# A change to a kernel

A Trainium2 kernel in raw Bass. Each change is traced through the code before it is run; then its result is given, and at the end why.

## The inputs

The reference program's inputs, by name, type and shape:

~~~text
x: float32 [2, 1024, 256]
ctx_1024: float32 [2, 77, 256]
L0_attn_Wq: float32 [256, 256]
L0_attn_bq: float32 [256]
L0_attn_Wk: float32 [256, 256]
L0_attn_bk: float32 [256]
L0_attn_Wv: float32 [256, 256]
L0_attn_bv: float32 [256]
L0_attn_q_scale: float32 [16]
L0_attn_q_bias: float32 [16]
L0_attn_k_scale: float32 [16]
L0_attn_k_bias: float32 [16]
L0_attn_v_scale: float32 [16]
L0_attn_v_bias: float32 [16]
L0_attn_Wo: float32 [256, 256]
L0_attn_bo: float32 [256]
L0_xattn_Wq: float32 [256, 256]
L0_xattn_bq: float32 [256]
L0_xattn_Wk: float32 [256, 256]
L0_xattn_bk: float32 [256]
L0_xattn_Wv: float32 [256, 256]
L0_xattn_bv: float32 [256]
L0_xattn_Wo: float32 [256, 256]
L0_xattn_bo: float32 [256]
L0_ffn_router_w: float32 [8, 256]
L0_ffn_router_b: float32 [8]
L0_ffn_expert_w: float32 [8, 256, 256]
L0_ffn_expert_b: float32 [8, 256]
L1_attn_qkv_w: float32 [256, 768]
L1_attn_qkv_b: float32 [768]
L1_attn_out_w: float32 [256, 256]
L1_attn_out_b: float32 [256]
L1_xattn_Wq: float32 [256, 256]
L1_xattn_bq: float32 [256]
L1_xattn_Wk: float32 [256, 256]
L1_xattn_bk: float32 [256]
L1_xattn_Wv: float32 [256, 256]
L1_xattn_bv: float32 [256]
L1_xattn_gamma: float32 [256]
L1_xattn_beta: float32 [256]
L1_ffn_Wr: float32 [256, 8]
L1_ffn_br: float32 [8]
L1_ffn_W1: float32 [8, 256, 1024]
L1_ffn_b1: float32 [8, 1024]
L1_ffn_W2: float32 [8, 1024, 256]
L1_ffn_b2: float32 [8, 256]
~~~

## The kernel

This version passes the check below. Parts that the changes do not touch are left out, as marked.

~~~python
from contextlib import ExitStack
import concourse.bass as bass
from concourse import mybir
F32 = mybir.dt.float32
BF16 = mybir.dt.bfloat16
I32 = mybir.dt.int32
U32 = mybir.dt.uint32
ALU = mybir.AluOpType
ACT = mybir.ActivationFunctionType
AX = mybir.AxisListType
P = 128
B, S, D = 2, 1024, 256
KD = D // P
NH, HD = 16, 16
T = B * S // P
TB = T // B
C = 77
E, F = 8, 1024
KF = F // P
BANK = 512
G = 4
NG = NH // G
NU = B * NG
SLOT = 32
# ... lines 25 to 32 left out
SCALE = HD ** -0.5
TOPK = 32
LOWEST = -3.0e38
# ... lines 36 to 42 left out
    def f32(self, n):
        a = self.at
        self.at += n
        assert self.at <= self.size, (self.at, self.size)
        return self.arena[:, a:a + n]
    def bf16(self, n):
        return self.f32((n + 1) // 2).bitcast(BF16)
def fills(causal):
    out = []
    for i in range(TB):
        keys = (i + 1) * P if causal else S
        for k in range(0, keys, BANK):
            out.append((i, k // BANK, min(BANK, keys - k)))
    return out
def build(nc, a, out):
# ... lines 58 to 64 stand in the diff
            return sems[name]
        SIZE = 53200
        arena = ctx.enter_context(nc.sbuf_tensor("arena", [P, SIZE], F32))
        PS = ctx.enter_context(nc.psum_tensor("banks", [P, 8, BANK], F32))
        R = Region(arena, SIZE)
        def scratch(name, shape, dt=F32):
            return nc.dram_tensor(name, shape, dt, kind="Internal").ap()
        parts_dram = [scratch(f"parts{l}", [2, NPART, B * D, S], BF16) for l in range(2)]
        v_dram = [scratch(f"v{l}", [NU, P, TB, G * SLOT]) for l in range(2)]
        o_dram = [scratch(f"o{l}", [B * D, S]) for l in range(2)]
# ... lines 75 to 80 left out
        hT = R.f32(KD * B * S).rearrange("p (k n) -> p k n", k=KD)
        ident = R.f32(P)
# ... lines 83 to 90 left out
        std = R.f32(T)
        rstd = R.f32(T)
# ... lines 93 to 99 stand in the diff
        b_out = [R.f32(D) for _ in range(2)]
        b_qk1 = R.f32(4)
        ln_scale = R.f32(3 * HD).rearrange("p (s d) -> p s d", s=3)
        ln_bias = R.f32(3 * HD).rearrange("p (s d) -> p s d", s=3)
        cmean = R.f32(9 * NH)
        xb_out = R.f32(D)
        gamma, beta = R.f32(D), R.f32(D)
        xq_b = [R.f32(KD) for _ in range(2)]
# ... lines 108 to 120 stand in the diff
                        ("L0_xattn_Wq", 0), ("L1_xattn_Wq", 1), ("L0_xattn_Wo", 0)]
# ... lines 122 to 128 stand in the diff
            ZW = 2048
            zero_tile = R.f32(ZW)
            tmp = R.f32(P)
            @block.sync
            def _(sp):
                def load(dst, src, name):
                    sp.dma_start(dst, src).then_inc(sem(name), 16)
                for b in range(B):
                    for t in range(0, TB, 4):
                        load(x[:, b * TB + t:b * TB + t + 4, :],
# ... lines 139 to 166 left out
                for l in range(2):
                    rows = xs_dram[l].rearrange("(p r) d -> p (r d)", p=P)
                    for n0 in range(0, NS * D, ZW):
                        w = min(ZW, NS * D - n0)
                        sp.dma_start(rows[:, n0:n0 + w], zero_tile[:, 0:w]).then_inc(sem("xs_clear"), 16)
            @block.gpsimd
            def _(pool):
                pool.memset(zero_tile, 0.0).then_inc(sem("zeroed"), 1)
                pool.memset(tmp, 0.0).then_inc(sem("const"), 1)
# ... lines 176 to 185 stand in the diff
                          allow_small_or_imprecise_dtypes=True).then_inc(sem("const"), 1)
                pool.wait_ge(sem("const"), 10)
                pool.affine_select(out=ident, in_=tmp, compare_op=ALU.not_equal, fill=1.0, base=0,
                                   pattern=[[-1, P]], channel_multiplier=1).then_inc(sem("const"), 1)
                pool.affine_select(out=hmask, in_=hmask, compare_op=ALU.is_ge, fill=0.0, base=0,
                                   pattern=[[-HD, 8]], channel_multiplier=1).then_inc(sem("const"), 1)
                pool.affine_select(out=upper, in_=onesb, compare_op=ALU.is_gt, fill=0.0, base=0,
                                   pattern=[[1, P]], channel_multiplier=-1).then_inc(sem("const"), 1)
                pool.affine_select(out=future, in_=tmp, compare_op=ALU.is_ge, fill=MASKED, base=0,
# ... lines 195 to 206 stand in the diff
            @block.vector
            def _(dve):
                dve.wait_ge(sem("w0_in"), W0_IN)
                flat = w_qkv[0].rearrange("p k (h d) -> p (k h) d", d=HD)
                dve.tensor_reduce(cmean, flat, AX.X, ALU.add).then_inc(sem("centre"), 1)
                dve.wait_ge(sem("centre"), 1)
                dve.tensor_scalar(cmean, cmean, 1.0 / HD, None, ALU.mult).then_inc(sem("centre"), 1)
                dve.wait_ge(sem("centre"), 2)
                dve.tensor_tensor(flat, flat, cmean.unsqueeze(2).to_broadcast([P, 9 * NH, HD]),
                                  ALU.subtract).then_inc(sem("centre"), 1)
            @block.tensor
            def _(pe):
                pe.wait_ge(sem("const"), CONST)
                pe.wait_ge(sem("xw_in"), XW_IN)
                for n in range(len(xw_names)):
                    if n >= 2:
                        pe.wait_ge(sem("xwT"), n - 1)
# ... lines 224 to 234 left out
                pe.wait_ge(sem("xwT"), len(xw_names))
# ... lines 236 to 256 left out
            def _(dve):
                dve.wait_ge(sem("const"), CONST)
                for n in range(len(xw_names)):
                    dve.wait_ge(sem("xwT_ps"), n + 1)
                    src = PS[:, n % 2, 0:KD * D].rearrange("p (k n) -> p k n", k=KD)
                    if n < 4:
                        dve.tensor_copy(xw_t[n], src).then_inc(sem("xwT"), 1)
# ... lines 264 to 270 stand in the diff
                for l in range(2):
                    for half in range(KD):
                        dve.wait_ge(sem("kt_ps"), n + 1)
                        if n:
                            dve.wait_ge(sem("kblk"), n * B)
                        dve.tensor_scalar(kt_raw[:, 0, :], PS[:, 3 + n % 2, 0:B * C], xk_b[l][:, half:half + 1], None,
                                          ALU.add).then_inc(sem("kt"), 1)
# ... lines 278 to 280 left out
                                              hmask.unsqueeze(2).to_broadcast([P, 8, C]), ALU.mult).then_inc(sem("kblk"), 1)
                        n += 1
                n = 0
                for l in range(2):
                    for b in range(B):
                        dve.wait_ge(sem("vx_ps"), n + 1)
                        if n:
                            dve.wait_ge(sem("xv"), n)
                        dst = xv[l][0:C, b, :, 0:HD]
                        dve.tensor_tensor(vx_raw[0:C], PS[0:C, 5 + n % 2, 0:D], xv_b[l][0:C], ALU.add).then_inc(sem("vx"), 1)
                        dve.wait_ge(sem("vx"), n + 1)
                        if l == 1:
                            dve.tensor_tensor(vx_mask[0:C], vx_raw[0:C], vx_raw[0:C], ALU.is_equal).then_inc(sem("vxm"), 1)
                            dve.wait_ge(sem("vxm"), b + 1)
                            dve.copy_predicated(dst, vx_mask[0:C].rearrange("p (h d) -> p h d", h=NH),
                                                vx_raw[0:C].rearrange("p (h d) -> p h d", h=NH)).then_inc(sem("xv"), 1)
                        else:
# ... lines 298 to 313 stand in the diff
                dve.wait_ge(sem(x_sem), x_val)
                for t in range(T):
# ... lines 316 to 320 left out
                dve.tensor_scalar(std, mv[:, :, 1], LN_EPS, None, ALU.add).then_inc(sem(s + "_var"), 1)
# ... lines 322 to 326 left out
                                      ALU.mult).then_inc(sem(s + "_h"), 1)
            @block.scalar
            def _(act):
                act.wait_ge(sem(s + "_var"), 1)
                act.activation(std, std, ACT.Sqrt).then_inc(sem(s + "_std"), 1)
                for t in range(T):
                    act.wait_ge(sem(s + "_tr"), t + 1)
                    act.copy(hT[:, :, t * P:(t + 1) * P],
                             PS[:, 6 + t % 2, 0:KD * P].rearrange("p (k n) -> p k n", k=KD)).then_inc(sem(s + "_hT"), 1)
            @block.tensor
            def _(pe):
                pe.wait_ge(sem("const"), CONST)
                for t in range(T):
                    pe.wait_ge(sem(s + "_h"), t + 1)
                    if t >= 2:
                        pe.wait_ge(sem(s + "_hT"), t - 1)
                    for k in range(KD):
                        mm = pe.transpose(PS[:, 6 + t % 2, k * P:(k + 1) * P], h[:, t, k * P:(k + 1) * P], ident)
                    mm.then_inc(sem(s + "_tr"), 1)
        def add_bias(block, s, bias, wsem, wval):
            @block.gpsimd
            def _(pool):
                pool.wait_ge(sem(s + "_h"), T)
                pool.wait_ge(sem(wsem), wval)
                pool.tensor_tensor(x, x, bias.unsqueeze(1).to_broadcast([P, T, D]), ALU.add).then_inc(sem(s + "_xb"), 1)
        def split_chunks(s, R_parts, u_bufs, source, dest):
            def act_part(act, i):
                if i < 16:
                    ps, bias, ready, val = source(i)
                    act.wait_ge(sem(ready), val)
                    if i >= 3:
# ... lines 358 to 364 stand in the diff
                    act.activation(dest(i - 1, 1), src, ACT.Identity).then_inc(sem(s + "_s2"), 1)
            def pool_part(pool, i):
                if i < 16:
                    pool.wait_ge(sem(s + "_s1"), i + 1)
                    pool.tensor_tensor(u_bufs[i % 3], u_bufs[i % 3], dest(i, 0), ALU.subtract).then_inc(sem(s + "_r1"), 1)
                if i >= 1 and i - 1 < 16:
                    pool.wait_ge(sem(s + "_s2"), i)
                    pool.wait_ge(sem(s + "_r1"), i)
                    pool.tensor_tensor(dest(i - 1, 2), u_bufs[(i - 1) % 3], dest(i - 1, 1), ALU.subtract).then_inc(sem(s + "_s3"), 1)
# ... lines 374 to 376 left out
            sp.wait_ge(sem(s + "_s1"), 8 * (b + 1))
# ... lines 378 to 383 left out
        def qkv0(block):
# ... lines 385 to 395 left out
            def dest(i, n):
                return parts[i // TB][:, n, :, (i % TB) * P:(i % TB + 1) * P]
# ... lines 398 to 414 left out
                        pe.wait_ge(sem(s + "_n"), t + 1)
                        if t >= 2:
                            pe.wait_ge(sem(s + "_s1"), t - 1)
# ... lines 418 to 442 left out
                        dve.reciprocal(ss[t % 4], ss[t % 4]).then_inc(sem(s + "_rs"), 1)
            @block.scalar
            def _(act):
                for i in range(T):
                    act.wait_ge(sem(s + "_var"), i + 1)
                    act.activation(ss[i % 4], ss[i % 4], ACT.Sqrt).then_inc(sem(s + "_std"), 1)
                    if i >= 4:
                        act_split(act, i - 4)
                for i in range(T - 4, T + 1):
                    act_split(act, i)
# ... lines 453 to 459 left out
                    pool.wait_ge(sem(s + "_rs"), t + 1)
# ... lines 461 to 466 left out
                                       ALU.add).then_inc(sem(s + "_n"), 1)
# ... lines 468 to 484 left out
            def _(sp):
                for t in range(T):
                    sp.wait_ge(sem(s + "_v"), t + 1)
                    b = t // TB
                    sp.dma_start(v_dram[0][b * NG:(b + 1) * NG, :, t % TB, :].rearrange("g p n -> p g n"),
                                 vt[t % 2].rearrange("p (g j) s -> p g (j s)", g=NG)).then_inc(sem(f"{s}_vst{t % 2}"), 16)
                    if t == TB + 5:
                        store_parts(sp, s, 0, 0, parts)
                store_parts(sp, s, 0, 1, parts)
        def qkv1(block):
# ... lines 495 to 499 left out
            def where(i):
                b, m, half = i // 8, (i % 8) // 2, i % 2
                return b, m, half
            def source(i):
                b, m, half = where(i)
                return PS[:, 4 + i % 2, :], b_qk1[:, m:m + 1], s + "_ps", i + 1
            def dest(i, n):
                b, m, half = where(i)
                return parts[b][:, n, m, half * BANK:(half + 1) * BANK]
# ... lines 509 to 511 left out
                pe.wait_ge(sem("w_in"), W_IN)
# ... lines 513 to 516 left out
                        pe.wait_ge(sem(s + "_s1"), i - 1)
# ... lines 518 to 529 left out
            def _(act):
                act.wait_ge(sem("w_in"), W_IN)
                for i in range(17):
                    act_split(act, i)
            @block.gpsimd
            def _(pool):
                pool.wait_ge(sem("e0_x"), T)
                for v in vt:
                    pool.memset(v[:, :, HD:SLOT], 1.0).then_inc(sem(s + "_vpad"), 1)
                for i in range(17):
                    pool_split(pool, i)
            @block.vector
            def _(dve):
                dve.wait_ge(sem("w_in"), W_IN)
# ... lines 544 to 553 left out
            def _(sp):
                for t in range(T):
                    sp.wait_ge(sem(s + "_v"), t + 1)
                    b = t // TB
                    sp.dma_start(v_dram[1][b * NG:(b + 1) * NG, :, t % TB, :].rearrange("g p n -> p g n"),
                                 vt[t % 2].rearrange("p (g j) s -> p g (j s)", g=NG)).then_inc(sem(f"{s}_vst{t % 2}"), 16)
                for b in range(B):
                    store_parts(sp, s, 1, b, parts)
        def attention(block, l, causal):
# ... lines 563 to 659 left out
            def pv(pe, u, r, kt):
# ... lines 661 to 664 left out
                for bank in range(2):
                    c0, c1 = max(lo, bank * BANK), (bank + 1) * BANK
# ... lines 667 to 675 left out
                pe.wait_ge(sem("const"), CONST)
# ... lines 677 to 706 left out
            def _(act):
                def unit(u):
                    for st in range(STEPS):
# ... lines 710 to 716 left out
                        act.activation(prob[st % PR][:, lo:S], score[st % 2][:, lo:S], ACT.Exp,
                                       scale=SCALE).then_inc(sem(s + "_exp"), 1)
# ... lines 719 to 722 left out
            def _(dve):
# ... lines 724 to 731 left out
                def maxima(u):
                    for f in range(NF):
                        j, i, kb, w = unit_fills[f]
# ... lines 735 to 761 left out
        def project(block, l):
            s, at, lns = f"p{l}", f"a{l}", ("ln0", "ln3")[l]
# ... lines 764 to 772 left out
                sp.dma_start(OT, o_dram[l].rearrange("(c p) t -> p c t", p=P)).then_inc(sem(s + "_ot"), 16)
# ... lines 774 to 785 left out
                dve.wait_ge(sem(s + "_ot"), 16)
# ... lines 787 to 791 left out
                    dve.wait_ge(sem(s + "_y"), t + 1)
                    dve.tensor_tensor(x[:, t, :], x[:, t, :], PS[:, t % 2, 0:D], ALU.add).then_inc(sem(s + "_x"), 1)
            @block.tensor
            def _(pe):
                for t in range(T):
# ... lines 797 to 800 left out
                    if t == 0:
                        pe.wait_ge(sem("w_in"), W_IN)
                    for k in range(KD):
                        mm = pe.matmul(PS[:, t % 2, 0:D], OT[:, b * KD + k, (t % TB) * P:(t % TB + 1) * P],
                                       w_out[l][:, k, :], start=(k == 0), stop=(k == KD - 1))
                    mm.then_inc(sem(s + "_y"), 1)
# ... lines 807 to 1002 stand in the diff
                                     z_dram[b].rearrange("h t p d -> (h t p d)").rearrange("(t p d) -> p t d", t=TB, p=P)
                                     ).then_inc(sem(f"{s}_z{b}"), 16)
                @block.vector
                def _(dve):
                    for b in range(B):
                        dve.wait_ge(sem(f"{s}_z{b}"), 16)
                        for t in range(b * TB, (b + 1) * TB):
                            dve.tensor_tensor(h[:, t, :], h[:, t, :], z[:, t, :], ALU.add).then_inc(sem(s + "_hz"), 1)
# ... lines 1011 to 1028 left out
                def _(act):
                    act.wait_ge(sem(s + "_var2"), 1)
                    act.activation(std, std, ACT.Sqrt).then_inc(sem(s + "_std2"), 1)
                @block.gpsimd
                def _(pool):
                    for t in range(T):
                        pool.wait_ge(sem(s + "_n2"), t + 1)
                        pool.tensor_tensor(h[:, t, :], h[:, t, :], gamma, ALU.mult).then_inc(sem(s + "_g2"), 1)
                        pool.wait_ge(sem(s + "_g2"), t + 1)
                        pool.tensor_tensor(h[:, t, :], h[:, t, :], beta, ALU.add).then_inc(sem(s + "_gb"), 1)
        def moe(block, l, free_sem, free_val):
            s, lns = f"e{l}", ("ln2", "ln5")[l]
# ... lines 1041 to 1140 left out
                def _(act):
                    for e in range(E):
                        act.wait_ge(sem(s + "_wep"), e + 1)
                        act.copy(WeT[:, e * KD * D:(e + 1) * KD * D], PS[:, 4 + e % 2, :]).then_inc(sem(s + "_weT"), 1)
            @block.scalar
            def _(act):
                act.wait_ge(sem(s + "_ld"), 1)
                act.activation(tb, ta, ACT.Exp).then_inc(sem(s + "_le"), 1)
# ... lines 1149 to 1221 left out
            def _(pool):
                pool.wait_ge(sem(s + "_pos"), 1)
                pool.wait_ge(sem("xs_clear"), 16 * 2 * -(-NS * D // 2048))
                pool.wait_ge(sem(lns + "_h"), T)
                for t in range(T):
                    pool.indirect_dma_start(
                        out=xs_dram[l], out_offset=bass.IndirectOffsetOnAxis(ap=posi[:, t:t + 1], axis=0),
# ... lines 1229 to 1231 left out
                for t in range(T):
                    if t >= NY:
                        pool.wait_ge(sem(s + "_x"), t - NY + 1)
# ... lines 1235 to 1243 stand in the diff
                with eng.Fori(1, NS // 2) as i:
                    body(eng, i * 2, 0, 2, i)
                    body(eng, i * 2 + 1, 1, 3, i)
                body(eng, NS - 1, 0, 2, NS // 2)
# ... lines 1248 to 1267 left out
            def _(pe):
# ... lines 1269 to 1274 left out
                def body(pe, st, r, used, n):
# ... lines 1276 to 1284 left out
                    if not big:
                        if used > 1:
                            pe.wait_ge(sem(s + "_yb"), st - 1)
                        ps = PS[:, 2 + r, 0:D]
                        for k in range(KD):
                            pe.matmul(ps, xsT[r][:, k, :], WeT[:, bass.ds(e * (KD * D) + k * D, D)], start=(k == 0), stop=False)
                        pe.matmul(ps, onesb[0:NPART, :], b1[:, bass.ds(e * D, D)], start=False, stop=True).then_inc(sem(s + "_y"), 1)
# ... lines 1292 to 1294 left out
                    for half in range(2):
                        ps = PS[:, 2 + half, :]
# ... lines 1297 to 1310 left out
                    ps = PS[:, 6, 0:D]
                    for k in range(KF):
                        pe.matmul(ps, h1T[0][:, k, :], W2[:, bass.ds(e * (KF * D) + k * D, D)], start=(k == 0), stop=False)
                    pe.matmul(ps, onesb[0:NPART, :], b2[:, bass.ds(e * D, D)], start=False, stop=True).then_inc(sem(s + "_y"), 1)
                tiles(pe, body)
            @block.scalar
            def _(act):
                def body(act, st, r, used, n):
# ... lines 1319 to 1323 left out
                    act.wait_ge(sem(s + "_y"), st + 1)
# ... lines 1325 to 1329 left out
            def _(dve):
                if big:
                    def body(dve, st, r, used, n):
                        dve.wait_ge(sem(s + "_h1tp"), st + 1)
                        dve.tensor_copy(h1T[0].rearrange("p (a k) n -> p a (k n)", a=2), PS[:, 4:6, :]).then_inc(sem(s + "_h1T"), 1)
                    tiles(dve, body)
                for t in range(T):
                    dve.wait_ge(sem(f"{s}_yg{t % NY}"), 16 * (t // NY + 1))
                    dve.scalar_tensor_tensor(out=x[:, t, :], in0=yg[t % NY], scalar=gate[:, t:t + 1], in1=x[:, t, :],
                                             op0=ALU.mult, op1=ALU.add).then_inc(sem(s + "_x"), 1)
# ... lines 1340 to 1364 left out
            def _(sp):
                for t in range(T):
                    sp.wait_ge(sem("e1_x"), t + 1)
                    sp.dma_start(out[t // TB, (t % TB) * P:(t % TB + 1) * P, :], x[:, t, :]).then_inc(sem("out"), 16)
                sp.wait_ge(sem("out"), 16 * T)
# ... lines 1370 to 1384 left out
~~~

## The check

Each version is built for the chip and then run in the instruction-level simulator with its race detector on. The run must end, and the outputs must be finite and agree with the reference within bounds. A version can fail by a data race, a semaphore race, a deadlock, NaN or inf, wrong values, a read of memory that it has not written, or a refusal by the build. The simulator fills memory that was never written with NaN and refuses most reads of bytes that still belong to an earlier tile.

## Change 1, to the kernel above

~~~diff
--- before.py
+++ after.py
@@ -58,7 +58,7 @@
     ctx = ExitStack()
     with ctx:
         sems = {}
-        KEPT = ("const", "w_in", "xw_in", "kblk", "xv", "xwo", "xs_clear", "x_in", "out", "e0_x")
+        KEPT = ("const", "w_in", "xw_in", "kblk", "xv", "xs_clear", "x_in", "out", "e0_x")
         def sem(name):
             if name not in sems:
                 sems[name] = nc.alloc_semaphore(name)
@@ -93,7 +93,6 @@
         count = R.f32(32)
         order = R.f32(E)
         hmask = R.f32(8)
-        pick = R.f32(NG * D).rearrange("p (g n) -> p g n", g=NG)
         base_mark = R.at
         w_qkv = [R.f32(3 * 3 * D).rearrange("p (k n) -> p k n", k=3) for _ in range(2)]
         w_out = [R.f32(KD * D).rearrange("p (k n) -> p k n", k=KD) for _ in range(2)]
@@ -108,13 +107,13 @@
         xk_b = [R.f32(KD) for _ in range(2)]
         xv_b = [R.f32(D) for _ in range(2)]
         xwqT = [R.f32(KD * D).rearrange("p (k n) -> p k n", k=KD) for _ in range(2)]
-        xwo = R.f32(NG * D).rearrange("p (g n) -> p g n", g=NG)
+        xwo = R.f32(KD * D).rearrange("p (k n) -> p k n", k=KD)
         ctxT = R.f32(KD * B * C).rearrange("p (k n) -> p k n", k=KD)
         kblk = [R.f32(B * KD * 8 * C).rearrange("p (b k j c) -> p b k j c", b=B, k=KD, j=8) for _ in range(2)]
         xv = [R.f32(B * NH * SLOT).rearrange("p (b h s) -> p b h s", b=B, h=NH) for _ in range(2)]
         work_mark = R.at
         W0_IN, XW_IN, W_IN = 16 * 12, 16 * (8 + 2 * 5), 16 * 13
-        CONST = 33
+        CONST = 17
         def prepare(block):
             R.at = work_mark
             xw_names = [("L0_xattn_Wk", 0), ("L0_xattn_Wv", 0), ("L1_xattn_Wk", 1), ("L1_xattn_Wv", 1),
@@ -122,7 +121,6 @@
             xw_raw = [R.f32(KD * D).rearrange("p (k n) -> p k n", k=KD) for _ in xw_names]
             xw_t = [R.f32(KD * D).rearrange("p (k n) -> p k n", k=KD) for _ in range(4)]
             ctx_raw = R.f32(B * D).rearrange("p (b d) -> p b d", b=B)
-            ctx_wo = R.f32(KD * D).rearrange("p (k n) -> p k n", k=KD)
             kt_raw = R.f32(KD * B * C).rearrange("p (k n) -> p k n", k=KD)
             vx_raw = R.f32(D)
             vx_mask = R.f32(D).bitcast(I32)
@@ -176,10 +174,9 @@
                 pool.memset(onesf, 1.0).then_inc(sem("const"), 1)
                 pool.memset(onesb, 1.0).then_inc(sem("const"), 1)
                 pool.memset(hmask, 1.0).then_inc(sem("const"), 1)
-                pool.memset(pick.rearrange("p g n -> p (g n)"), 0.0).then_inc(sem("const"), 1)
-                pool.memset(xwo.rearrange("p g n -> p (g n)"), 0.0).then_inc(sem("const"), 1)
                 for l in range(2):
-                    pool.memset(xv[l].rearrange("p b h s -> p (b h s)"), 0.0).then_inc(sem("const"), 1)
+                    pool.memset(xv[l][:, :, :, 0:HD], 0.0).then_inc(sem("const"), 1)
+                    pool.memset(xv[l][:, :, :, HD:SLOT], 1.0).then_inc(sem("const"), 1)
                 pool.iota(count, pattern=[[1, 32]], base=0, channel_multiplier=0,
                           allow_small_or_imprecise_dtypes=True).then_inc(sem("const"), 1)
                 pool.iota(order, pattern=[[-1, E]], base=E, channel_multiplier=0,
@@ -195,12 +192,7 @@
                                    pattern=[[-1, P]], channel_multiplier=1).then_inc(sem("const"), 1)
                 pool.affine_select(out=futureT, in_=tmp, compare_op=ALU.is_ge, fill=MASKED, base=0,
                                    pattern=[[1, P]], channel_multiplier=-1).then_inc(sem("const"), 1)
-                for j in range(G):
-                    for g in range(NG):
-                        blk = pick[:, g, (g * G + j) * HD:(g * G + j + 1) * HD]
-                        pool.affine_select(out=blk, in_=blk, compare_op=ALU.not_equal, fill=1.0, base=-SLOT * j,
-                                           pattern=[[-1, HD]], channel_multiplier=1).then_inc(sem("const"), 1)
-                pool.wait_ge(sem("const"), 15 + 16)
+                pool.wait_ge(sem("const"), 15)
                 pool.affine_select(out=hmask, in_=hmask, compare_op=ALU.is_ge, fill=0.0, base=HD - 1,
                                    pattern=[[HD, 8]], channel_multiplier=-1).then_inc(sem("const"), 1)
                 pool.tensor_copy(identb, ident).then_inc(sem("const"), 1)
@@ -264,7 +256,7 @@
                     elif n < 6:
                         dve.tensor_copy(xwqT[n - 4], src).then_inc(sem("xwT"), 1)
                     else:
-                        dve.tensor_copy(ctx_wo, src).then_inc(sem("xwT"), 1)
+                        dve.tensor_copy(xwo, src).then_inc(sem("xwT"), 1)
                 dve.wait_ge(sem("ctxT_ps"), 1)
                 dve.tensor_copy(ctxT, PS[:, 2, 0:KD * B * C].rearrange("p (k n) -> p k n", k=KD)).then_inc(sem("ctxT"), 1)
                 n = 0
@@ -298,16 +290,6 @@
                             dve.tensor_copy(dst, vx_raw[0:C].rearrange("p (h d) -> p h d", h=NH)).then_inc(sem("xv"), 1)
                         n += 1
                 dve.wait_ge(sem("xv"), 2 * B)
-            wo_rows = scratch("wo_rows", [D, D])
-            @block.sync
-            def _(sp):
-                sp.wait_ge(sem("xwT"), len(xw_names))
-                sp.dma_start(wo_rows.rearrange("(k p) n -> p k n", p=P), ctx_wo).then_inc(sem("wo_st"), 16)
-                sp.wait_ge(sem("wo_st"), 16)
-                sp.wait_ge(sem("const"), CONST)
-                for j in range(G):
-                    src = wo_rows.rearrange("(g j d) n -> j d g n", g=NG, j=G)
-                    sp.dma_start(xwo[SLOT * j:SLOT * j + HD], src[j]).then_inc(sem("xwo"), 16)
         def ln(block, s, x_sem, x_val, transposed=True):
             @block.vector
             def _(dve):
@@ -358,7 +340,7 @@
                         act.wait_ge(sem(s + "_s3"), i - 2)
                     kw = {} if bias is None else {"bias": bias}
                     act.activation(u_bufs[i % 3], ps, ACT.Identity, **kw).then_inc(sem(s + "_u"), 1)
-                    act.activation(dest(i, 0), ps if not isinstance(ps, tuple) else ps[0], ACT.Identity, **kw).then_inc(sem(s + "_s1"), 1)
+                    act.activation(dest(i, 0), ps, ACT.Identity, **kw).then_inc(sem(s + "_s1"), 1)
                 if i >= 1 and i - 1 < 16:
                     act.wait_ge(sem(s + "_r1"), i)
                     src = u_bufs[(i - 1) % 3]
@@ -807,196 +789,257 @@
         def cross(block, l, top):
             s, lns = f"x{l}", ("ln1", "ln4")[l]
             R.at = work_mark
-            HC = 4 * C
-            cell = R.f32(1)
+            cell = R.f32(2 * 10).rearrange("p (r n) -> p r n", r=2)
             qt = [R.f32(KD * P).rearrange("p (k n) -> p k n", k=KD) for _ in range(2)]
             sc = [R.f32(NH * C).rearrange("p (h c) -> p h c", h=NH) for _ in range(2)]
-            left = [R.f32(NH * C).rearrange("p (h c) -> p h c", h=NH) for _ in range(2)]
             ex = [R.f32(NH * C).rearrange("p (h c) -> p h c", h=NH) for _ in range(2)]
+            left = [R.f32(NH * C).rearrange("p (h c) -> p h c", h=NH) for _ in range(2)] if top else None
             m8 = [R.f32(NH * 8 * 4).rearrange("p (r h e) -> p r h e", r=4, h=NH) for _ in range(2)]
             rs = [R.f32(NH) for _ in range(2)]
             wT = [R.f32(NH * P).rearrange("p (h n) -> p h n", h=NH) for _ in range(2)]
             ot = [R.f32(NG * P).rearrange("p (g n) -> p g n", g=NG) for _ in range(2)]
-            wo = xwo if l == 0 else pick
+            cx = [R.f32(D) for _ in range(2)]
+            ct = [R.f32(KD * P).rearrange("p (k n) -> p k n", k=KD) for _ in range(2)]
             if l == 1:
                 z_dram = scratch("z", [B, NH, TB, P, HD])
-                zb = [R.f32(D) for _ in range(2)]
                 z = R.f32(T * D).rearrange("p (t d) -> p t d", t=T)
-            WITH = 1 if top else 0
+            GROUPS = ((0, 6, 0, 0), (6, 2, 1, 0), (8, 4, 1, 2 * C), (12, 4, 2, 0))
+            OUTS = ((0, 0, 2, 6 * C), (12 * C, 2, 1, 4 * C))
+            QB, WB, OB, TB7 = 3, 4, 6, 7
+            NLAG = 2 if top else 3
+            def late(v):
+                return not isinstance(v, int) or v > 0
+            def inside(t):
+                return not isinstance(t, int) or 0 <= t < T
             def each(body):
-                def run(eng, b):
-                    if b == 0:
-                        body(eng, 0, 0, 0, 0, 0)
-                        body(eng, 0, 1, 1, 1, 0)
-                        with eng.Fori(1, TB // 2) as i:
-                            body(eng, 0, i * 2, 0, 2, i)
-                            body(eng, 0, i * 2 + 1, 1, 3, i)
-                    else:
-                        with eng.Fori(TB // 2, TB) as i:
-                            body(eng, 1, i * 2, 0, 2, i)
-                            body(eng, 1, i * 2 + 1, 1, 3, i)
+                def run(eng):
+                    for t in range(-1, 4):
+                        body(eng, t, t % 2)
+                    with eng.Fori(2, 7) as i:
+                        body(eng, i * 2, 0)
+                        body(eng, i * 2 + 1, 1)
+                    for t in range(14, T + 3):
+                        body(eng, t, t % 2)
                 return run
-            def cols(t):
-                return slice(t * P, (t + 1) * P) if isinstance(t, int) else bass.ds(t * P, P)
-            def pe_front(pe, b, t, r, used):
-                if used:
-                    pe.wait_ge(sem(s + "_y"), t)
-                    if used > 0:
-                        pe.wait_ge(sem(s + "_xd"), t)
-                for half in range(KD):
-                    for k in range(KD):
-                        mm = pe.matmul(PS[:, 6, half * P:(half + 1) * P], xwqT[l][:, k, half * P:(half + 1) * P],
-                                       hT[:, k, cols(t)], start=(k == 0), stop=(k == KD - 1))
-                mm.then_inc(sem(s + "_q"), 1)
-                pe.wait_ge(sem(s + "_qt"), t * KD + KD)
-                if used:
-                    pe.wait_ge(sem(s + "_scout"), t)
-                for c in range(4):
-                    kb = kblk[l][:, b, c // 2, (c % 2) * 4:(c % 2) * 4 + 4, :]
-                    mm = pe.matmul(PS[:, c, 0:HC], qt[r][:, c // 2, :], kb.rearrange("p j c -> p (j c)"),
-                                   start=True, stop=True)
-                mm.then_inc(sem(s + "_s"), 1)
-            def pe_back(pe, b, t, r, used):
-                pe.wait_ge(sem(s + "_w"), t + 1)
-                for c in range(4):
-                    if used or c >= 2:
-                        pe.wait_ge(sem(s + "_wt"), t * 4 + c - 1)
-                    for j in range(4):
-                        mm = pe.transpose(PS[0:C, 4 + c % 2, j * P:(j + 1) * P], ex[r][:, c * 4 + j, :], ident)
-                    mm.then_inc(sem(s + "_wtp"), 1)
-                pe.wait_ge(sem(s + "_wt"), t * 4 + 4)
-                if used:
-                    pe.wait_ge(sem(s + "_ot"), t)
-                for g in range(NG):
-                    for j in range(G):
-                        mm = pe.matmul(PS[SLOT * j:SLOT * (j + 1), 7, g * P:(g + 1) * P], xv[l][0:C, b, g * G + j, :],
-                                       wT[r][0:C, g * G + j, :], start=True, stop=True)
-                mm.then_inc(sem(s + "_op"), 1)
-                pe.wait_ge(sem(s + "_ot"), t + 1)
-                for g in range(NG):
-                    mm = pe.matmul(PS[:, 6, 0:D], ot[r][:, g, :], wo[:, g, :], start=(g == 0), stop=(g == NG - 1))
-                mm.then_inc(sem(s + "_y"), 1)
             @block.tensor
             def _(pe):
                 pe.wait_ge(sem(lns + "_hT"), T)
                 pe.wait_ge(sem("kblk"), 4 * B)
                 pe.wait_ge(sem("xv"), 2 * B)
-                pe.wait_ge(sem("xwo"), 16 * G)
-                def body(eng, b, t, r, used, n):
-                    pe_front(eng, b, t, r, used)
-                    pe_back(eng, b, t, r, used)
-                run = each(body)
-                for b in range(B):
-                    run(pe, b)
+                def query(t, r):
+                    if late(t - 4) and l == 0:
+                        pe.wait_ge(sem(s + "_xd"), t - 4)
+                    if late(t):
+                        pe.wait_ge(sem(s + "_qt"), t * KD)
+                    for half in range(KD):
+                        for k in range(KD):
+                            mm = pe.matmul(PS[:, QB, half * P:(half + 1) * P], xwqT[l][:, k, half * P:(half + 1) * P],
+                                           hT[:, k, t * P:(t + 1) * P], start=(k == 0), stop=(k == KD - 1))
+                    mm.then_inc(sem(s + "_q"), 1)
+                def scores(t, r, b):
+                    pe.wait_ge(sem(s + "_qt"), t * KD + KD)
+                    if late(t):
+                        pe.wait_ge(sem(s + "_scout"), t * 2)
+                    for h0, hn, bank, col in GROUPS:
+                        kb = kblk[l][:, b, h0 // 8, h0 % 8:h0 % 8 + hn, :]
+                        mm = pe.matmul(PS[:, bank, col:col + hn * C], qt[r][:, h0 // 8, :],
+                                       kb.rearrange("p j c -> p (j c)"), start=True, stop=True)
+                    mm.then_inc(sem(s + "_s"), 1)
+                def turn_weights(t, r, c):
+                    if c == 0:
+                        pe.wait_ge(sem(s + "_w"), t + 1)
+                    if late(t * 4 + c - 1):
+                        pe.wait_ge(sem(s + "_wt"), t * 4 + c - 1)
+                    for j in range(4):
+                        mm = pe.transpose(PS[0:C, WB + c % 2, j * P:(j + 1) * P], ex[r][:, c * 4 + j, :], ident)
+                    mm.then_inc(sem(s + "_wtp"), 1)
+                def context(t, r, b):
+                    pe.wait_ge(sem(s + "_wt"), t * 4 + 4)
+                    if late(t):
+                        pe.wait_ge(sem(s + "_ot"), t)
+                    for g in range(NG):
+                        for j in range(G):
+                            mm = pe.matmul(PS[SLOT * j:SLOT * (j + 1), OB, g * P:(g + 1) * P], xv[l][0:C, b, g * G + j, :],
+                                           wT[r][0:C, g * G + j, :], start=True, stop=True)
+                    mm.then_inc(sem(s + "_op"), 1)
+                def turn_context(t, r):
+                    pe.wait_ge(sem(s + "_ot"), t + 1)
+                    if late(t):
+                        pe.wait_ge(sem(s + "_n"), t)
+                    for g in range(NG):
+                        mm = pe.transpose(PS[:, TB7, g * P:(g + 1) * P], ot[r][:, g, :], ident)
+                    mm.then_inc(sem(s + "_otp"), 1)
+                def output(t, r):
+                    pe.wait_ge(sem(s + "_n"), t + 1)
+                    if late(min(t + 5, T) * KD):
+                        pe.wait_ge(sem(s + "_qt"), min(t + 5, T) * KD)
+                    for k in range(KD):
+                        mm = pe.transpose(PS[:, QB, k * P:(k + 1) * P], cx[r][:, k * P:(k + 1) * P], ident)
+                    mm.then_inc(sem(s + "_ctp"), 1)
+                    pe.wait_ge(sem(s + "_ct"), t + 1)
+                    for k in range(KD):
+                        mm = pe.matmul(PS[:, QB, D:2 * D], ct[r][:, k, :], xwo[:, k, :], start=(k == 0), stop=(k == KD - 1))
+                    mm.then_inc(sem(s + "_y"), 1)
+                for t in range(-1, T + 3):
+                    r, o = t % 2, (t + 1) % 2
+                    if inside(t + 1):
+                        query(t + 1, o)
+                    if inside(t - 1):
+                        turn_weights(t - 1, o, 0)
+                        turn_weights(t - 1, o, 1)
+                    if inside(t + 1):
+                        scores(t + 1, o, (t + 1) // TB)
+                    if inside(t - 1):
+                        turn_weights(t - 1, o, 2)
+                        turn_weights(t - 1, o, 3)
+                        context(t - 1, o, (t - 1) // TB)
+                    if inside(t - 2):
+                        turn_context(t - 2, r)
+                    if inside(t - 3) and l == 0:
+                        output(t - 3, o)
             @block.scalar
             def _(act):
-                def body(act, b, t, r, used, n):
+                def queries(t, r):
                     act.wait_ge(sem(s + "_q"), t + 1)
                     for half in range(KD):
-                        act.activation(qt[r][:, half, :], PS[:, 6, half * P:(half + 1) * P], ACT.Identity,
+                        act.activation(qt[r][:, half, :], PS[:, QB, half * P:(half + 1) * P], ACT.Identity,
                                        bias=xq_b[l][:, half:half + 1]).then_inc(sem(s + "_qt"), 1)
-                    if top:
-                        act.wait_ge(sem(s + "_s"), t + 1)
-                        if used > 1:
-                            act.wait_ge(sem(s + "_d"), t - 1)
-                            act.wait_ge(sem(s + "_topped"), (t - 1) * NH)
-                        act.copy(sc[r].rearrange("p (c j) k -> p c (j k)", c=4), PS[:, 0:4, 0:HC]).then_inc(sem(s + "_scout"), 1)
-                    act.wait_ge(sem(s + "_d"), t + 1)
-                    act.activation(ex[r], ex[r], ACT.Exp, scale=SCALE if top else 1.0).then_inc(sem(s + "_e"), 1)
-                    for c in range(4):
-                        act.wait_ge(sem(s + "_wtp"), t * 4 + c + 1)
-                        act.copy(wT[r][0:C, c * 4:c * 4 + 4, :], PS[0:C, 4 + c % 2, :].rearrange("p (j n) -> p j n", j=4)
-                                 ).then_inc(sem(s + "_wt"), 1)
-                run = each(body)
-                for b in range(B):
-                    run(act, b)
+                def copy_weights(t, r, c):
+                    act.wait_ge(sem(s + "_wtp"), t * 4 + c + 1)
+                    if late(t - 1):
+                        act.wait_ge(sem(s + "_op"), t - 1)
+                    act.copy(wT[r][0:C, c * 4:c * 4 + 4, :], PS[0:C, WB + c % 2, :].rearrange("p (j n) -> p j n", j=4)
+                             ).then_inc(sem(s + "_wt"), 1)
+                def body(act, t, r):
+                    o = 1 - r
+                    if top and inside(t - 1):
+                        act.wait_ge(sem(s + "_d2"), t)
+                        act.activation(left[o], left[o], ACT.Exp, scale=SCALE).then_inc(sem(s + "_e2"), 1)
+                    if inside(t + 1):
+                        queries(t + 1, o)
+                    if inside(t - 1):
+                        copy_weights(t - 1, o, 0)
+                        copy_weights(t - 1, o, 1)
+                    if top and inside(t + 1):
+                        act.wait_ge(sem(s + "_s"), t + 2)
+                        if late(t):
+                            act.wait_ge(sem(s + "_d"), t)
+                            act.wait_ge(sem(s + "_k0"), t * NH)
+                        for c0, bank, nb, w in OUTS:
+                            act.copy(sc[o].rearrange("p h c -> p (h c)")[:, c0:c0 + nb * w].rearrange("p (a n) -> p a n", a=nb),
+                                     PS[:, bank:bank + nb, 0:w]).then_inc(sem(s + "_scout"), 1)
+                    if inside(t - 1):
+                        copy_weights(t - 1, o, 2)
+                        copy_weights(t - 1, o, 3)
+                    if inside(t):
+                        act.wait_ge(sem(s + "_d"), t + 1)
+                        act.activation(ex[r], ex[r], ACT.Exp, scale=SCALE if top else 1.0).then_inc(sem(s + "_e"), 1)
+                    if inside(t - 1):
+                        act.wait_ge(sem(s + "_op"), t)
+                        if late(t - 2):
+                            act.wait_ge(sem(s + "_otp"), t - 2)
+                        act.copy(ot[o], PS[:, OB, :].rearrange("p (g n) -> p g n", g=NG)).then_inc(sem(s + "_ot"), 1)
+                    if l == 0 and inside(t - 3):
+                        act.wait_ge(sem(s + "_ctp"), t - 2)
+                        if late(t - 4):
+                            act.wait_ge(sem(s + "_y"), t - 4)
+                        act.copy(ct[o], PS[:, QB, 0:D].rearrange("p (k n) -> p k n", k=KD)).then_inc(sem(s + "_ct"), 1)
+                each(body)(act)
             @block.gpsimd
             def _(pool):
-                def body(pool, b, t, r, used, n):
-                    pool.wait_ge(sem(s + "_m"), (t + 1) * (NH if top else 1))
-                    if top:
-                        pool.wait_ge(sem(s + "_scout"), t + 1)
-                    if used > 1:
-                        pool.wait_ge(sem(s + "_wtp"), (t - 1) * 4)
-                    src = m8[r][:, 0, :, 0:1]
-                    pool.tensor_tensor(ex[r], sc[r], src.to_broadcast([P, NH, C]), ALU.subtract).then_inc(sem(s + "_d"), 1)
-                    if top:
-                        pool.wait_ge(sem(s + "_rs"), t + 1)
-                        pool.tensor_tensor(ex[r], ex[r], rs[r].unsqueeze(2).to_broadcast([P, NH, C]), ALU.mult).then_inc(sem(s + "_w"), 1)
-                run = each(body)
-                for b in range(B):
-                    run(pool, b)
+                def less_max(dst, src, r):
+                    return pool.tensor_tensor(dst, src, m8[r][:, 0, :, 0:1].to_broadcast([P, NH, C]), ALU.subtract)
+                def body(pool, t, r):
+                    o = 1 - r
+                    if top and inside(t - 1):
+                        pool.wait_ge(sem(s + "_topped"), t * NH)
+                        less_max(left[o], left[o], o).then_inc(sem(s + "_d2"), 1)
+                        pool.wait_ge(sem(s + "_e2"), t)
+                        pool.wait_ge(sem(s + "_e"), t)
+                        pool.tensor_tensor(ex[o], ex[o], left[o], ALU.subtract).then_inc(sem(s + "_w"), 1)
+                    if inside(t):
+                        pool.wait_ge(sem(s + "_m"), (t + 1) * (NH if top else 1))
+                        if late(t - 1):
+                            pool.wait_ge(sem(s + "_wtp"), (t - 1) * 4)
+                        less_max(ex[r], sc[r], r).then_inc(sem(s + "_d"), 1)
+                each(body)(pool)
             @block.vector
             def _(dve):
                 if l == 0:
                     dve.wait_ge(sem("ln1_xb"), 1)
-                def back(dve, t, r, used, n):
-                    dve.wait_ge(sem(s + "_op"), t + 1)
-                    dve.tensor_copy(ot[r], PS[:, 7, :].rearrange("p (g n) -> p g n", g=NG)).then_inc(sem(s + "_ot"), 1)
-                    dve.wait_ge(sem(s + "_y"), t + 1)
-                    if l == 0:
-                        row = x[:, t, :] if isinstance(t, int) else x[:, bass.ds(t, 1), :].rearrange("p a d -> p (a d)")
-                        dve.tensor_tensor(row, row, PS[:, 6, 0:D], ALU.add).then_inc(sem(s + "_xd"), 1)
-                    else:
-                        if used > 1:
-                            dve.wait_ge(sem(f"{s}_zst{r}"), 16 * n)
-                        dve.tensor_copy(zb[r], PS[:, 6, 0:D]).then_inc(sem(s + "_xd"), 1)
-                def body(dve, b, t, r, used, n):
+                else:
+                    dve.wait_ge(sem(lns + "_h"), T)
+                def largest(t, r):
                     hn = t * NH
-                    if top:
-                        dve.wait_ge(sem(s + "_scout"), t + 1)
-                        if used > 1:
-                            dve.wait_ge(sem(s + "_d"), t - 1)
-                        dve.memset(cell, 0.0)
-                        for k in range(4):
-                            if k:
-                                dve.wait_ge(sem(f"{s}_k{k - 1}"), hn + NH)
-                                dve.memset(cell, 0.0)
-                            for hd in range(NH):
-                                src = (sc if k == 0 else left)[r][:, hd, :]
-                                dve.max(m8[r][:, k, hd, :], src).then_inc(sem(s + "_m" if k == 0 else f"{s}_m{k}"), 1)
-                            dve.wait_ge(sem(s + "_m" if k == 0 else f"{s}_m{k}"), hn + NH)
-                            dve.memset(cell, 0.0)
-                            for hd in range(NH):
-                                src = (sc if k == 0 else left)[r][:, hd, :]
-                                dve.match_replace(out=left[r][:, hd, :], in_to_replace=m8[r][:, k, hd, :], in_values=src,
-                                                  imm_value=LOWEST).then_inc(sem(f"{s}_k{k}" if k < 3 else s + "_topped"), 1)
-                        dve.wait_ge(sem(s + "_topped"), hn + NH)
-                        dve.wait_ge(sem(s + "_e"), t + 1)
-                        dve.scalar_tensor_tensor(out=ex[r], in0=left[r], scalar=LOWEST, in1=ex[r], op0=ALU.is_equal,
-                                                 op1=ALU.mult).then_inc(sem(s + "_sel"), 1)
-                        dve.wait_ge(sem(s + "_sel"), t + 1)
-                    else:
-                        dve.wait_ge(sem(s + "_s"), t + 1)
-                        if used > 1:
-                            dve.wait_ge(sem(s + "_d"), t - 1)
-                        dve.tensor_scalar(sc[r].rearrange("p (c j) k -> p c (j k)", c=4), PS[:, 0:4, 0:HC], -3.4028234e38, None,
-                                          ALU.max).then_inc(sem(s + "_scout"), 1)
-                        dve.wait_ge(sem(s + "_scout"), t + 1)
-                        dve.tensor_reduce(m8[r][:, 0, :, 0], sc[r], AX.X, ALU.max).then_inc(sem(s + "_m"), 1)
-                        dve.wait_ge(sem(s + "_e"), t + 1)
-                    dve.tensor_reduce(rs[r], ex[r], AX.X, ALU.add).then_inc(sem(s + "_sum"), 1)
+                    dve.wait_ge(sem(s + "_scout"), t * 2 + 2)
+                    dve.memset(cell[:, r, 8:9], 0.0)
+                    if late(t - 1):
+                        dve.wait_ge(sem(s + "_w"), t - 1)
+                        dve.memset(cell[:, r, 9:10], 0.0)
+                    for k in range(4):
+                        if k:
+                            dve.wait_ge(sem(f"{s}_k{k - 1}"), hn + NH)
+                            dve.memset(cell[:, r, 2 * k:2 * k + 1], 0.0)
+                        for hd in range(NH):
+                            src = (sc if k == 0 else left)[r][:, hd, :]
+                            dve.max(m8[r][:, k, hd, :], src).then_inc(sem(s + "_m" if k == 0 else f"{s}_m{k}"), 1)
+                        dve.wait_ge(sem(s + "_m" if k == 0 else f"{s}_m{k}"), hn + NH)
+                        dve.memset(cell[:, r, 2 * k + 1:2 * k + 2], 0.0)
+                        for hd in range(NH):
+                            src = (sc if k == 0 else left)[r][:, hd, :]
+                            dve.match_replace(out=left[r][:, hd, :], in_to_replace=m8[r][:, k, hd, :], in_values=src,
+                                              imm_value=LOWEST).then_inc(sem(f"{s}_k{k}" if k < 3 else s + "_topped"), 1)
+                def maxima(t, r):
+                    dve.wait_ge(sem(s + "_s"), t + 1)
+                    if late(t - 1):
+                        dve.wait_ge(sem(s + "_d"), t - 1)
+                    for c0, bank, nb, w in OUTS:
+                        dve.tensor_scalar(sc[r].rearrange("p h c -> p (h c)")[:, c0:c0 + nb * w].rearrange("p (a n) -> p a n", a=nb),
+                                          PS[:, bank:bank + nb, 0:w], -3.4028234e38, None, ALU.max).then_inc(sem(s + "_scout"), 1)
+                    dve.wait_ge(sem(s + "_scout"), t * 2 + 2)
+                    dve.tensor_reduce(m8[r][:, 0, :, 0], sc[r], AX.X, ALU.max).then_inc(sem(s + "_m"), 1)
+                def normalize(t, r):
+                    o = PS[:, TB7, :].rearrange("p (h s) -> p h s", h=NH)
+                    dve.wait_ge(sem(s + "_otp"), t + 1)
+                    dve.tensor_scalar(rs[r], o[:, :, HD], 1e-30, None, ALU.max).then_inc(sem(s + "_sum"), 1)
                     dve.wait_ge(sem(s + "_sum"), t + 1)
                     dve.reciprocal(rs[r], rs[r]).then_inc(sem(s + "_rs"), 1)
-                    if not top:
-                        dve.wait_ge(sem(s + "_rs"), t + 1)
-                        dve.tensor_tensor(ex[r], ex[r], rs[r].unsqueeze(2).to_broadcast([P, NH, C]), ALU.mult).then_inc(sem(s + "_nrm"), 1)
-                        dve.wait_ge(sem(s + "_nrm"), t + 1)
+                    dve.wait_ge(sem(s + "_rs"), t + 1)
+                    if late(t - 1):
+                        if l == 0:
+                            dve.wait_ge(sem(s + "_ctp"), t - 1)
+                        else:
+                            dve.wait_ge(sem(f"{s}_zst{r}"), (t - r) * 8)
+                    dve.tensor_tensor(cx[r].rearrange("p (h d) -> p h d", h=NH), o[:, :, 0:HD],
+                                      rs[r].unsqueeze(2).to_broadcast([P, NH, HD]), ALU.mult).then_inc(sem(s + "_n"), 1)
+                def body(dve, t, r):
+                    o = 1 - r
+                    if inside(t):
+                        if top:
+                            largest(t, r)
+                        else:
+                            maxima(t, r)
+                    if inside(t - NLAG):
+                        normalize(t - NLAG, r if NLAG == 2 else o)
+                    if not top and inside(t):
+                        dve.wait_ge(sem(s + "_e"), t + 1)
                         dve.tensor_scalar(ex[r], ex[r], 0.0, None, ALU.max).then_inc(sem(s + "_w"), 1)
-                    back(dve, t, r, used, t // 2 if isinstance(t, int) else n)
-                run = each(body)
-                for b in range(B):
-                    run(dve, b)
+                    if l == 0 and inside(t - 3):
+                        dve.wait_ge(sem(s + "_y"), t - 2)
+                        row = x[:, t - 3, :] if isinstance(t, int) else x[:, bass.ds(t - 3, 1), :].rearrange("p a d -> p (a d)")
+                        dve.tensor_tensor(row, row, PS[:, QB, D:2 * D], ALU.add).then_inc(sem(s + "_xd"), 1)
+                each(body)(dve)
             if l == 1:
                 @block.sync
                 def _(sp):
-                    def body(sp, b, t, r, used, n):
-                        sp.wait_ge(sem(s + "_xd"), t + 1)
+                    def store(t, r):
+                        sp.wait_ge(sem(s + "_n"), t + 1)
                         sp.dma_start(z_dram[b].rearrange("h t p d -> t p h d")[t - b * TB],
-                                     zb[r].rearrange("p (h d) -> p h d", h=NH)).then_inc(sem(f"{s}_zst{r}"), 16)
-                    run = each(body)
+                                     cx[r].rearrange("p (h d) -> p h d", h=NH)).then_inc(sem(f"{s}_zst{r}"), 16)
                     for b in range(B):
-                        run(sp, b)
+                        with sp.Fori(b * TB // 2, (b + 1) * TB // 2) as i:
+                            store(i * 2, 0)
+                            store(i * 2 + 1, 1)
                         for r in range(2):
                             sp.wait_ge(sem(f"{s}_zst{r}"), 16 * (b + 1) * TB // 2)
                         sp.dma_start(z[:, b * TB:(b + 1) * TB, :],
@@ -1235,9 +1278,6 @@
                     pool.indirect_dma_start(
                         out=yg[t % NY], out_offset=None, in_=ys_dram[l],
                         in_offset=bass.IndirectOffsetOnAxis(ap=posi[:, t:t + 1], axis=0)).then_inc(sem(f"{s}_yg{t % NY}"), 16)
-            @block.vector
-            def _(dve):
-                pass
             def tiles(eng, body):
                 body(eng, 0, 0, 0, 0)
                 body(eng, 1, 1, 1, 0)
~~~

### Trace

1. Hunks in order.
- KEPT loses "xwo"; `pick` is removed; `xwo` becomes [P, 2, 256]; CONST goes 33→17; `ctx_wo` is removed.
- Pool: the `pick`/`xwo` memsets go, and each `xv[l]` gets two memsets (0.0 and 1.0). The 16 pick selects go and the wait becomes 15.
- Vector: `xwo` is copied straight from PSUM. The `wo_rows` round trip is deleted.
- split_chunks: the tuple case goes.
- `cross` is rewritten: scores in banks 0-2, QB=3, WB=4/5, OB=6, TB7=7, skewed over t=-1..18, with semaphores _q, _qt, _s, _scout, _w, _wt, _wtp, _op, _ot, _otp, _n, _ctp, _ct, _y, _xd, _d, _d2, _e, _e2.
- An empty vector block is deleted.

2. Const count. tmp, onesf, onesb and hmask make 4, the four xv memsets 8, the two iotas 10, which matches `wait_ge(sem("const"), 10)`. The selects ident, hmask, upper, future and futureT give 15. The second hmask select and identb give 17 = CONST.

3. Space. Kept memory falls by 1024 + 512 floats. `cross` gains cx and ct (1024) and 19 in `cell`, and loses zb (512) at l=1. The total does not grow.

4. `xwo` handoff. Who writes it before `output` reads it? `dve.tensor_copy(xwo, src)` does, in prepare, and `pe.wait_ge(sem("xwT"), len(xw_names))` in prepare covers that copy for the PE. The removed "xwo" wait only covered the DMA that is gone.

5. Layout. GROUPS puts 6·77=462 columns in bank 0, 154+308=462 in bank 1 and 308 in bank 2, so none passes 512. OUTS reads two 462-wide rows and one of 308 into flat offsets 0 and 924: heads 0-11, then 12-15. The ones columns HD:SLOT put the weight sum on row 32j+16; after the transpose `o[:, :, HD]` reads it. The top path computes exp(sc−max) minus exp(left−max), where the replaced entries give 0, so the kept 32 remain. The arithmetic holds.

6. Loop coverage. t runs -1..3, then i=2..6 gives 4..13, then 14..18. Inside the Fori, t+1≤14 and t-3≥1, so `inside` returning True for a register is right. The stores count (t-r)*8 per parity: 16 at t=2, 64 after one b. They agree.

7. Buffer reuse. wT: `_op >= t-1` covers context(t-2). ot[o] for t-1: `_otp >= t-2` covers turn t-3. ex: `_wtp >= (t-1)*4` covers t-2. sc[o] for t+1: `_d >= t` and `_k0 >= t*NH` cover t-1. left: `_w >= t-1` covers the subtraction of t-2. ct: `_y >= t-4` covers output(t-5). cx at l=0: `_ctp >= t-1` covers output(t-2). All match their distance of two.

8. Banks other than 3. WB chunk 4t+c needs copy 4t+c-2, a count of 4t+c-1, as waited. OB waits `_ot >= t`; TB7 waits `_n >= t`; scores wait `_scout >= 2t`. These are closed.

9. Deadlock, top case. PE(t) query(t+1) needs xd≥t-3, from vector trip t-1, which needs y of output(t-4) in PE(t-1). That needs n≥t-3 (vector trip t-2) and ct from scalar trip t-1. Scalar trip t-1 needs d(t-1), fed by the first maxima of vector trip t-1, ahead of its add. No cycle. In the non-top case output(t-3) needs normalize(t-3) in vector trip t, before the add in that trip. Again no cycle.

10. Bank 3 at l=0, middle trip. It holds the query and transposed context in columns 0-255 and y in 256-511. Readers are scalar (`queries`, ct) and vector (`row` plus `PS[:, QB, D:2 * D]`). At t=8, query(9) waits xd≥5, so adds 0..4 are done, and output(4) was the last y. Then output(5) waits qt≥20, queries 0..9. The bank is clear of readers.

11. Bank 3, last trips. Does anything still order output against the previous add once queries stop? At t=15 `inside(16)` is false, so no `_xd` wait is issued. output(12) waits n≥13 and qt≥32. With NLAG=3, normalize(12) is in vector trip 15 and add(11) in trip 14, earlier on the strict FIFO, so n≥13 orders them. With NLAG=2, normalize(12) is in vector trip 14 *before* add(11) of the same trip, so n≥13 does not cover add(11).

12. Other routes for NLAG=2 at l=0. PE(15) also waits w≥15, from `_topped` of largest(14), earlier than add(11); ot≥14 and op-related counts do not come from the add. So the transposes of output(12) into bank 3 are unordered with add(11) reading bank 3. Its y matmul is saved: ct(12) follows e(15), fed by largest(15), behind add(11). At t=16, ct(13) follows e2(15), fed by `_topped` of largest(15), and the transposes of output(13), behind normalize(13); both largest(15) and normalize(13) precede add(12). Thus output(13) can write columns 256-511, the very bytes add(12) reads, with no wait. output(14) and output(15) are the same. The Trainium skill's PSUM page states that a TensorE write and a VectorE read on one bank and quadrant at once collide, disjoint columns included.

13. Is l=0 the top layer? The call is left out. The non-top path scrubs NaN from scores (`-3.4028234e38`, max) and weights (max 0.0), and `if l == 1` scrubs NaN from v by `is_equal` with itself. These belong together and suggest that l=1 is non-top and l=0 is top, but no printed line settles it.

14. Weighing. Counts, layout, space and deadlock close. The one open place is bank 3 after the last query: if l=0 is top, the vector add of tile t-1 is unordered with output(t) for t=12..15. In time the add normally comes well before, so values would likely be right, while a detector of missing order would report it. If l=0 is non-top, `_n` closes it. The forecast is a data race on PSUM bank 3, held with moderate confidence.

Verdict before the run: it fails with a data race (chance of passing: 45 in 100).

### Result

The version failed with a data race.

~~~text
PsumBankConflict: PSUM bank conflict (core 0): PE WRITE(banks) and the earlier DVE READ(banks) both use PSUM bank 3, partitions 0-31, and nothing orders them: the earlier instruction is DVE instruction #2878 and engine PE is only synchronized with DVE instructions through #2877.
Prior Instruction I-7550 : DVE TensorTensor wait:S[x0_y]>=12 out=[dt.float32@arena_set+2816:[[53200, 128], [1, 256]]] in=[dt.float32@arena_set+2816:[[53200, 128], [1, 256]], dt.float32@banks_set+1792:[[4096, 128], [1, 256]]] op=AluOpType.add  update:S[x0_xd]++1
Current Instruction I-6004 :  PE Matmult wait:S[x0_qt]>=32 out=[dt.float32@banks_set+1536:[[4096, 128], [1, 128]]] in=[dt.float32@arena_set+12288:[[53200, 128], [1, 128]], dt.float32@arena_set+43668:[[53200, 128], [1, 128]]] start_tensor_calc=True stop_tensor_calc=True is_transpose=True tile_size=(128, 128) tile_position=(0, 0) 
~~~

## Trying a fix

Steps 11 and 12 found this: I-7550 is add(11), waiting `x0_y` for 12, and I-6004 is the first transpose of output(12), waiting `x0_qt` for 32, in bank 3. The rewritten `output` lacks an `_xd` wait; it must supply a count of t before its transposes.

~~~diff
--- before.py
+++ after.py
@@ -872,4 +872,6 @@
                 def output(t, r):
                     pe.wait_ge(sem(s + "_n"), t + 1)
+                    if late(t):
+                        pe.wait_ge(sem(s + "_xd"), t)
                     if late(min(t + 5, T) * KD):
                         pe.wait_ge(sem(s + "_qt"), min(t + 5, T) * KD)
~~~

With `_xd` at t, adds 0 to t-1 have left bank 3 before output(t) writes it, and the scalar copy behind `_ctp` is ordered too. The next increment, add(t), needs the later `_y`, so no count races. Add(t-1) sits in vector trip t+2 and needs only tensor work through trip t+2, while output(t) is in trip t+3, so no cycle appears. A second fault hidden behind this one is the remaining risk. Chance of passing: 85 in 100.

The patched version passed the check.

The run confirms that the patched version passes the check; it was not run on a chip. The patch cures the fault. For `output(1)` to `output(11)` the new wait repeats the count that `query(t + 4)` already waited for, so it adds order only to outputs 12 to 15. There it gives up the overlap of the transposes with the previous add, which was the fault itself. The change is otherwise kept.

## Why change 1 failed

The deciding rule is on the Trainium skill's PSUM page: a TensorE write and a VectorE read of one bank and quadrant at the same time collide even at disjoint columns, and the reader mostly gets wrong data. Before the change, from the second tile on, `pe_front` waited for `_xd` of the previous tile before anything of the current tile was written to the shared bank.

On a chip. The program is exposed (not run). The reported pair is likely far apart in time, but `output(15)` follows `output(14)` directly on the PE, and its transposes and add 14 are released by the same two events, `_y` 15 and `normalize(15)`.

The trace in hindsight. The forecast was right, and so was the cause. Steps 11 and 12 decided it: no query at t=15, and `normalize(12)` ahead of add 11 in vector trip 14.

One claim of step 14 does not hold for t=15: "In time the add normally comes well before". `output(15)` is the PE's next work after `output(14)`, and add 14 waits on that same `_y`, so the two may well overlap (not run).

Step 13 rested on the left-out call; the `x0` in the message, together with the `NLAG = 2` order, settles that l=0 is the top layer. The recounted waits of steps 7 to 10 hold.

To carry over. When a software-pipelined kernel shares a PSUM bank between stages, check the drain trips, where the early stage stops and takes with it the wait that ordered a later stage's reader.
